# A change to a kernel

A Trainium2 kernel in raw Bass. Each change is traced through the code before it is run; then its result is given, and at the end why.

## The inputs

From the reference program:

~~~python
kernel_name = 'mk_vit_tower_cls_d1_tok_img768_r4_0b9cc5'
~~~

The reference program's inputs, by name, type and shape:

~~~text
x: float32 [16, 3, 96, 96]
cls_tok: float32 [1, 1, 192]
L0_tok_ln_gamma: float32 [3840]
L0_tok_ln_beta: float32 [3840]
L0_tok_W: float32 [192, 3840]
L0_tok_b: float32 [192]
L0_attn_wq: float32 [192, 192]
L0_attn_wk: float32 [192, 192]
L0_attn_wv: float32 [192, 192]
L0_attn_wo: float32 [192, 192]
L0_ffn_Wg: float32 [8, 192]
L0_ffn_bg: float32 [8]
L0_ffn_Wqkv: float32 [576, 192]
L0_ffn_bqkv: float32 [576]
L0_ffn_Wproj: float32 [192, 192]
L0_ffn_bproj: float32 [192]
L0_ffn_A: float32 [8, 16, 192]
L0_ffn_ba: float32 [8, 16]
L0_ffn_Bm: float32 [8, 576, 16]
L0_ffn_bb: float32 [8, 576]
~~~

## The kernel

This version passes the check below. Parts that the changes do not touch are left out, as marked.

~~~python
from contextlib import ExitStack
import concourse.bass as bass
from concourse import mybir
from concourse.alu_op_type import AluOpType as ALU
F32 = mybir.dt.float32
F32R = mybir.dt.float32r
BF16 = mybir.dt.bfloat16
U32 = mybir.dt.uint32
ACT = mybir.ActivationFunctionType
AX_X = mybir.AxisListType.X
P = 128
IMG = 16
CH = 3
GRID = 6
ROWS = 2 * GRID
WINS = GRID + 1
NPATCH = GRID * GRID
SEQ = NPATCH + 1
DIM = 192
HEADS = 12
HD = DIM // HEADS
EXP = 8
RANK = 16
TILES = IMG // 2
SLOT = 64
PDIM = 16 * 16 * 5 * CH
LN_EPS = 1e-5
LIN = DIM + EXP + 1
KB = DIM - P + EXP + 1
HALF = IMG // 2 * NPATCH
PAIR = 4 * HD
SMAX_SCALE = HD ** -0.5
C_ID = 0
C_SELW = C_ID + P
C_SELB = C_SELW + P
C_STACK = C_SELB + P
C_COS = C_STACK + 64
C_SIN = C_COS + HD
C_TOK = C_SIN + HD
C_NTOK = C_TOK + 1
C_ONE = C_NTOK + 1
C_W0 = C_ONE + 1
C_W1 = C_W0 + 1
C_SELS = C_W1 + 1
C_IOTA = C_SELS + 2
C_HALF = C_IOTA + EXP
C_MEAN = C_HALF + TILES
C_MASK = C_MEAN + 1
C_N = C_MASK + 6 * SEQ
# ... lines 50 to 52 left out
L_AR = L_QKV2 + 3 * 3 * DIM
L_P2 = L_AR + 2 * (P + EXP)
L_BAR = L_P2 + 2 * DIM
L_BP = L_BAR + P + EXP
L_N = L_BP + DIM
def vit_tower(nc, x, tokw, tokgb, lnb, cls, lw, con, out):
    with ExitStack() as ctx:
        def sb(name, shape, dt=F32):
            return ctx.enter_context(nc.sbuf_tensor(name, shape, dt))
        def sem(name):
            return ctx.enter_context(nc.semaphore(name))
# ... lines 64 to 68 left out
        win = sb("win", [P, CH, 10, DIM])
        wg = sb("wg", [P, 2, 10, DIM])
        ws = sb("ws", [P, CH, 8, 3 * P], F32R)
        gb = sb("gb", [P, CH * 10, 2])
        brow = sb("brow", [1, DIM + P])
        clsT = sb("clsT", [P, 2])
        cn = sb("cn", [P, C_N])
# ... lines 76 to 78 left out
        rows = sb("rows", [P, DIM])
        wmean = sb("wmean", [P, DIM])
        stT = sb("stT", [P, TILES, P])
        bmrep = sb("bmrep", [P, DIM])
# ... lines 83 to 92 left out
        rt = sb("rt", [P, 8, EXP])
# ... lines 94 to 106 left out
        pso = ctx.enter_context(nc.psum_tensor("pso", [P, 2, 512], F32))
        ppt = ctx.enter_context(nc.psum_tensor("ppt", [P, 2, 512], F32))
        bank = [pso[:, 0, :], pso[:, 1, :], ppt[:, 0, :], ppt[:, 1, :]]
        bank += [ctx.enter_context(nc.psum_tensor(f"bank{i}", [P, 512], F32)) for i in range(4, 8)]
        ident = cn[:, C_ID:C_ID + P]
        identb = mk[:, 0:P]
        maskb = mk[:, P:P + 6 * SEQ]
        d_x = [sem(f"d_x{c}") for c in range(CH)]
        d_w = [sem(f"d_w{c}") for c in range(CH)]
        d_gb, d_cn, d_misc, d_lw, d_out = sem("d_gb"), sem("d_cn"), sem("d_misc"), sem("d_lw"), sem("d_out")
        v_fill = sem("v_fill")
        v_wg = sem("v_wg")
        v_xl = sem("v_xl")
        v_wl = sem("v_wl")
        v_rows = sem("v_rows")
        v_rep = sem("v_rep")
        v_var = sem("v_var")
        v_eT = sem("v_eT")
# ... lines 125 to 138 left out
        a_xh = sem("a_xh")
        a_wh = sem("a_wh")
        a_sq = sem("a_sq")
        a_eT = sem("a_eT")
# ... lines 143 to 155 left out
        p_emb = sem("p_emb")
        p_rows = sem("p_rows")
        p_st = sem("p_st")
        p_sp = sem("p_sp")
        p_rep = sem("p_rep")
# ... lines 161 to 173 left out
        UNITS = 2 * TILES
        def x_bank(u):
            return bank[7 if u < TILES else 4]
        def gv(c):
            return gb[:, 10 * c:10 * c + 10, 0:1].to_broadcast([P, 10, DIM])
        @block.sync
        def _(sp):
            sp.dma_start(gb[:], tokgb).then_inc(d_gb, 16)
            for c in range(CH):
                sp.dma_start(win[:, c], tokw[:, c]).then_inc(d_w[c], 16)
            sp.dma_start(lws[:], lw).then_inc(d_lw, 16)
            for t in range(TILES):
                sp.wait_ge(v_h, TILES + t + 1)
                sp.dma_start(out[t], hid[:, t, :]).then_inc(d_out, 16)
            sp.wait_ge(d_out, 16 * TILES)
        @block.gpsimd
        def _(pool):
            nc.gpsimd.memset(qr[:], 0.0).then_inc(g_fill, 1)
            nc.gpsimd.memset(pr[:], 0.0).then_inc(g_fill, 1)
            nc.gpsimd.memset(pT[:], 0.0).then_inc(g_fill, 1)
            nc.gpsimd.memset(vs[:], 0.0).then_inc(g_fill, 1)
            nc.gpsimd.memset(xn[:], 1.0).then_inc(g_fill, 1)
            pool.wait_ge(d_cn, 16)
            nc.gpsimd.tensor_copy(mk[:, 0:P], cn[:, C_ID:C_ID + P])
            nc.gpsimd.tensor_copy(mk[:, P:P + 6 * SEQ], cn[:, C_MASK:C_N]).then_inc(g_fill, 1)
            pool.wait_ge(d_x[0], 16)
            pool.wait_ge(d_x[1], 16)
            nc.gpsimd.tensor_tensor(xsum[:], xin[:, 0], xin[:, 1], ALU.add).then_inc(g_sum, 1)
            pool.wait_ge(a_sq, 2)
            nc.gpsimd.tensor_tensor(xsq[:, 1], xsq[:, 0], xsq[:, 1], ALU.add).then_inc(g_sum, 1)
            pool.wait_ge(d_x[2], 16)
            pool.wait_ge(g_sum, 1)
            nc.gpsimd.tensor_tensor(xsum[:], xsum[:], xin[:, 2], ALU.add).then_inc(g_sum, 1)
            pool.wait_ge(a_sq, 3)
            pool.wait_ge(g_sum, 2)
            nc.gpsimd.tensor_tensor(xsq[:, 1], xsq[:, 1], xsq[:, 0], ALU.add).then_inc(g_sum, 1)
            pool.wait_ge(v_var, 1)
            nc.gpsimd.tensor_tensor(st[:, 3, :], st[:, 2, :], cn[:, C_HALF:C_HALF + TILES], ALU.pow).then_inc(g_rstd0, 1)
            def root(u):
                pool.wait_ge(v_mv, u + 1)
                if u >= 2:
                    pool.wait_ge(v_xn, u - 1)
                nc.gpsimd.tensor_tensor(mv[:, u % 2, 3:4], mv[:, u % 2, 2:3], cn[:, C_HALF:C_HALF + 1],
                                        ALU.pow).then_inc(g_rstd, 1)
            def rotate(u):
                h = HD // 2
                pool.wait_ge(v_rope, u + 1)
                if u >= 2:
                    pool.wait_ge(p_kt, u - 1)
                nc.gpsimd.tensor_tensor(qr[:, u % 2, :, 0:h], rc[:, :, 0:h], rs[:, :, h:HD], ALU.subtract)
                nc.gpsimd.tensor_tensor(qr[:, u % 2, :, h:HD], rc[:, :, h:HD], rs[:, :, 0:h], ALU.add).then_inc(g_qr, 1)
            def add_bias(u):
                pool.wait_ge(v_xn, u + 1)
                pool.wait_ge(d_lw, 16)
                nc.gpsimd.tensor_tensor(hid[:, u % TILES, :], hid[:, u % TILES, :], lws[:, L_BP:L_BP + DIM],
                                        ALU.add).then_inc(g_bias, 1)
            root(0)
            for u in range(UNITS):
                if u + 1 < UNITS:
                    root(u + 1)
                if u < TILES:
                    rotate(u)
                if TILES <= u + 1 < UNITS:
                    add_bias(u + 1)
        @block.scalar
        def _(act):
            for c in range(CH):
                act.dma_start(xin[:, c], x[:, c]).then_inc(d_x[c], 16)
                if c == 0:
                    act.dma_start(cn[:], con).then_inc(d_cn, 16)
            act.dma_start(brow[:], lnb).then_inc(d_misc, 16)
            act.dma_start(clsT[:], cls).then_inc(d_misc, 16)
            for c in range(CH):
                act.wait_ge(d_x[c], 16)
                nc.scalar.activation(xh[:, c], xin[:, c], ACT.Copy).then_inc(a_xh, 1)
                act.wait_ge(v_wg, c + 1)
                nc.scalar.activation(ws[:, c, :, 0:P], wg[:, c % 2, 0:8, 0:P], ACT.Copy)
                nc.scalar.activation(ws[:, c, :, 2 * P:2 * P + 64], wg[:, c % 2, 0:8, P:DIM], ACT.Copy).then_inc(a_wh, 1)
                if c == 2:
                    act.wait_ge(g_sum, 2)
                nc.scalar.activation(xsq[:, c % 2], xin[:, c], ACT.Square).then_inc(a_sq, 1)
            act.wait_ge(v_fill, 3)
            act.wait_ge(p_st, 1)
            for i in range(2):
                nc.scalar.activation(
                    stT[:, 4 * i:4 * i + 4, :].rearrange("p t (s q) -> p t s q", s=2)[:, :, :, 0:NPATCH],
                    bank[5 + i][:, 0:HALF].rearrange("p (t s q) -> p t s q", t=4, s=2), ACT.Copy).then_inc(a_stT, 1)
            act.wait_ge(p_emb, 1)
            for i in range(2):
                nc.scalar.activation(
                    eT[:, 0, 4 * i:4 * i + 4, :].rearrange("p t (s q) -> p t s q", s=2)[:, :, :, 0:NPATCH],
                    bank[i][:, 0:HALF].rearrange("p (t s q) -> p t s q", t=4, s=2), ACT.Copy).then_inc(a_eT, 1)
            def xt_evac(u):
                act.wait_ge(p_xt, u + 1)
                if u >= 1:
                    act.wait_ge(p_v, u)
                b = x_bank(u)
                nc.scalar.activation(xT[0:64, 1, :], b[0:64, P:2 * P], ACT.Copy)
                nc.scalar.activation(xT[:, 0, :], b[:, 0:P], ACT.Copy).then_inc(a_xt, 1)
            def router_exp(u):
                act.wait_ge(v_lg, u - TILES + 1)
                nc.scalar.activation(rt[:, 2, :], rt[:, 1, :], ACT.Exp, accum_out=rt[:, 3, 0:1]).then_inc(a_re, 1)
            def hw_evac(u):
                act.wait_ge(p_hw, u - TILES + 1)
                nc.scalar.activation(xwT[0:KB, :], bank[5][0:KB, P:2 * P], ACT.Copy)
                nc.scalar.activation(hwT[:], bank[5][:, 0:P], ACT.Copy).then_inc(a_hw, 1)
            def qr_evac(u):
                act.wait_ge(p_qk, u + 1)
                act.wait_ge(p_kt, u - 1)
                nc.scalar.activation(qr[:, u % 2, :, 0:HD], bank[6][:, 0:2 * DIM].rearrange("p (g d) -> p g d", d=HD),
                                     ACT.Copy).then_inc(a_qr, 1)
            def v_evac(u):
                act.wait_ge(g_fill, 4)
                act.wait_ge(p_v, u + 1)
                if u >= 2:
                    act.wait_ge(p_o, u - 1)
                v = vs[:, u % 2].rearrange("p (n s) d -> p n (s d)", s=2)
                for s in range(2):
                    at = s * (32 + HD)
                    e = nc.scalar.activation(v[:, :, at:at + HD], bank[7][:, 0:DIM].rearrange(
                        "p (n s d) -> p n s d", s=2, d=HD)[:, :, s, :], ACT.Copy)
                e.then_inc(a_v, 1)
            def qkt_evac(u):
                act.wait_ge(p_qt, u + 1)
                if u >= 2:
                    act.wait_ge(p_s, u - 1)
                nc.scalar.activation(qT[:, u % 2].rearrange("p b t -> p (b t)"), bank[5][:, 0:3 * P],
                                     ACT.Copy).then_inc(a_qt, 1)
                act.wait_ge(p_kt, u + 1)
                nc.scalar.activation(kT[:, u % 2].rearrange("p b t -> p (b t)"), bank[6][:, 0:3 * P],
                                     ACT.Copy).then_inc(a_kt, 1)
            def exps(u):
                act.wait_ge(v_p, u + 1)
                nc.scalar.activation(pr[:, :, :, 0:SEQ], pr[:, :, :, 0:SEQ], ACT.Exp, scale=SMAX_SCALE).then_inc(a_e, 1)
            def pt_evac(u):
                act.wait_ge(g_fill, 3)
                act.wait_ge(p_pt, u + 1)
                if u >= 1:
                    act.wait_ge(p_o, u)
                nc.scalar.activation(pT[:].rearrange("p (y b) s q -> p y (b s) q", y=2)[:, :, :, 0:SEQ],
                                     ppt[:, :, 0:3 * P].rearrange("p y (g q) -> p y g q", q=SLOT)[:, :, :, 0:SEQ],
                                     ACT.Copy).then_inc(a_pt, 1)
            def o_evac(u):
                act.wait_ge(p_o, u + 1)
                if u >= 1:
                    act.wait_ge(p_pr, u)
                for k, n in ((0, P), (1, 64)):
                    e = nc.scalar.activation(oT[0:n, k, :].rearrange("p (i q) -> p i q", i=2),
                                             ppt[0:n, :, SLOT * k:SLOT * k + SLOT], ACT.Copy)
                e.then_inc(a_ot, 1)
            for u in range(UNITS + 2):
                a, b = u - 1, u - 2
                if u < UNITS:
                    xt_evac(u)
                if 0 <= a < UNITS:
                    qkt_evac(a)
# ... lines 330 to 343 left out
        def _(dve):
            made = [0]
            def mark(ins):
                ins.then_inc(v_self, 1)
                made[0] += 1
                return made[0]
            def after(n):
                dve.wait_ge(v_self, n)
            nc.vector.memset(bank[4][:, 0:DIM], 0.0).then_inc(v_fill, 1)
            nc.vector.memset(bank[5][:, 0:HALF], 0.0)
            nc.vector.memset(bank[6][:, 0:HALF], 0.0).then_inc(v_fill, 1)
            z = mark(nc.vector.memset(stT[:], 0.0))
            nc.vector.memset(eT[:], 0.0).then_inc(v_fill, 1)
            dve.wait_ge(d_gb, 16)
            for c in range(CH):
                dve.wait_ge(d_w[c], 16)
                m = mark(nc.vector.tensor_tensor(wg[:, c % 2], win[:, c], gv(c), ALU.mult))
                after(m)
                for half in range(2):
                    lo, hi = (64, 128) if half == 0 else (0, 64)
                    ctr = wg[lo:hi, c % 2, half:4:2, :]
                    n = mark(nc.vector.tensor_tensor(ctr, ctr, wg[lo:hi, c % 2, 8:10, :], ALU.add))
                after(n)
                nc.vector.tensor_copy(rt[:, 0, 0:1], wg[:, c % 2, 0, 0:1]).then_inc(v_wg, 1)
                dve.wait_ge(a_xh, c + 1)
                nc.vector.tensor_tensor(xl[:, c], xin[:, c], xh[:, c].bitcast(F32), ALU.subtract).then_inc(v_xl, 1)
                dve.wait_ge(a_wh, c + 1)
                nc.vector.tensor_tensor(ws[:, c, :, P:2 * P], wg[:, c % 2, 0:8, 0:P],
                                        ws[:, c, :, 0:P].bitcast(F32), ALU.subtract)
                nc.vector.tensor_tensor(ws[:, c, :, 2 * P + 64:3 * P], wg[:, c % 2, 0:8, P:DIM],
                                        ws[:, c, :, 2 * P:2 * P + 64].bitcast(F32), ALU.subtract).then_inc(v_wl, 1)
            dve.wait_ge(p_rows, 1)
            nc.vector.tensor_copy(rows[:], bank[4][:, 0:DIM]).then_inc(v_rows, 1)
            dve.wait_ge(p_rep, 1)
            nc.vector.tensor_scalar(wmean[:], bank[4][:, 0:DIM], cn[:, C_MEAN:C_MEAN + 1], None, ALU.mult)
            m_rep = mark(nc.vector.tensor_copy(bmrep[:], bank[4][:, DIM:2 * DIM]))
            dve.wait_ge(d_misc, 32)
            after(z)
            cl = eT[:].rearrange("p c t (s q) -> p c t s q", s=2)
            for k in range(2):
                nc.vector.tensor_copy(cl[:, k, :, :, NPATCH],
                                      clsT[:, k:k + 1].unsqueeze(2).to_broadcast([P, TILES, 2]))
            dve.wait_ge(p_emb, 1)
            for i in range(2):
                nc.vector.tensor_copy(cl[:, 1, 4 * i:4 * i + 4, :, 0:NPATCH],
                                      bank[2 + i][:, 0:HALF].rearrange("p (t s q) -> p t s q", t=4, s=2)).then_inc(v_eT, 1)
            dve.wait_ge(p_sp, 1)
            dve.wait_ge(d_cn, 16)
            sp_ = bank[6][:, 0:2 * TILES].rearrange("p (t k) -> p k t", k=2)
            m = mark(nc.vector.tensor_copy(st[:, 0:2, :], sp_))
            after(m)
# ... lines 395 to 397 left out
            after(m)
            nc.vector.tensor_scalar(st[:, 2, :], st[:, 5, :], 0.0, LN_EPS, ALU.max, ALU.add).then_inc(v_var, 1)
            dve.wait_ge(g_rstd0, 1)
            m = mark(nc.vector.tensor_scalar(st[:, 6, :], st[:, 3, :], cn[:, C_TOK:C_TOK + 1],
                                             cn[:, C_NTOK:C_NTOK + 1], ALU.mult, ALU.add))
            after(m)
            after(m_rep)
            def token(u):
                dve.wait_ge(p_ht, u + 1)
                m = mark(nc.vector.scalar_tensor_tensor(hid[:, u, :], bank[5][:, 0:DIM], st[:, 6, u:u + 1],
                                                        bmrep[:], ALU.mult, ALU.add))
                after(m)
            def stats(u):
                if u >= TILES:
                    dve.wait_ge(v_h, u - TILES + 1)
                m = mark(nc.vector.bn_stats(bns[:, u % 2, :], hid[:, u % TILES, :]))
                after(m)
                m = mark(nc.vector.bn_aggr(mv[:, u % 2, 0:2], bns[:, u % 2, :]))
                after(m)
                nc.vector.tensor_scalar(mv[:, u % 2, 2:3], mv[:, u % 2, 1:2], LN_EPS, None, ALU.add).then_inc(v_mv, 1)
            def normalise(u):
                if u == 0:
                    dve.wait_ge(g_fill, 5)
                dve.wait_ge(g_rstd, u + 1)
                if u >= 2:
                    dve.wait_ge(p_xt, u - 1)
                if u >= TILES + 2:
                    dve.wait_ge(p_hw, u - TILES - 1)
                nc.vector.tensor_scalar(xn[:, u % 2, 0:DIM], hid[:, u % TILES, :], mv[:, u % 2, 0:1],
                                        mv[:, u % 2, 3:4], ALU.subtract, ALU.mult).then_inc(v_xn, 1)
            def rope(u):
                if u == 0:
                    dve.wait_ge(g_fill, 1)
                else:
                    dve.wait_ge(g_qr, u)
                dve.wait_ge(p_qk, u + 1)
                src = bank[6][:, 0:2 * DIM].rearrange("p (g d) -> p g d", d=HD)
                cos = cn[:, C_COS:C_COS + HD].unsqueeze(1).to_broadcast([P, 24, HD])
                sin = cn[:, C_SIN:C_SIN + HD].unsqueeze(1).to_broadcast([P, 24, HD])
                nc.vector.tensor_tensor(rc, src, cos, ALU.mult)
                nc.vector.tensor_tensor(rs, src, sin, ALU.mult).then_inc(v_rope, 1)
            def softmax_shift(u):
                dve.wait_ge(g_fill, 2)
                dve.wait_ge(p_s, u + 1)
                if u >= 1:
                    dve.wait_ge(p_pt, u)
                s = pso[:, :, 0:6 * SEQ].rearrange("p y (g k) -> p y g k", k=SEQ)
                m = mark(nc.vector.tensor_reduce(mx[:].rearrange("p (y g) -> p y g", y=2), s, AX_X, ALU.max))
                after(m)
                nc.vector.tensor_tensor(
                    pr[:].rearrange("p (y b) i k -> p y (b i) k", y=2)[:, :, :, 0:SEQ], s,
                    mx[:].rearrange("p (y g) -> p y g", y=2).unsqueeze(3).to_broadcast([P, 2, 6, SEQ]),
                    ALU.subtract).then_inc(v_p, 1)
            def divide(u):
                dve.wait_ge(a_e, u + 1)
                e = pr[:, :, :, 0:SEQ].rearrange("p g i k -> p (g i) k")
                m = mark(nc.vector.tensor_reduce(rec[:, 0, :], e, AX_X, ALU.add))
                after(m)
                m = mark(nc.vector.reciprocal(rec[:, 1, :], rec[:, 0, :]))
                after(m)
                nc.vector.tensor_tensor(e, e, rec[:, 1, :].unsqueeze(2).to_broadcast([P, HEADS, SEQ]),
                                        ALU.mult).then_inc(v_pn, 1)
            def residual(u):
                t = u % TILES
                dve.wait_ge(p_pr, u + 1)
                if u >= TILES:
                    dve.wait_ge(g_bias, u - TILES + 1)
                nc.vector.tensor_tensor(hid[:, t, :], hid[:, t, :], bank[4][:, 0:DIM],
                                        ALU.add).then_inc(v_h, 1)
            def router(u):
                n = u - TILES
# ... lines 469 to 471 left out
                dve.wait_ge(p_ar, n + 1)
                dve.wait_ge(d_lw, 16)
                m = mark(nc.vector.tensor_tensor(hal[:], bank[4][:, 0:P + EXP], lws[:, L_BAR:L_BAR + P + EXP], ALU.add))
                after(m)
                m = mark(nc.vector.max(rt[:, 0, :], lg))
                after(m)
                nc.vector.tensor_scalar(rt[:, 1, :], lg, rt[:, 0, 0:1], None, ALU.subtract).then_inc(v_lg, 1)
                m = mark(nc.vector.max_index(rti[:], rt[:, 0, :], lg))
                after(m)
# ... lines 481 to 492 left out
                nc.vector.tensor_tensor(hw[:].rearrange("p (e r) -> p e r", r=RANK),
                                        hal[:, 0:P].rearrange("p (e r) -> p e r", r=RANK),
                                        xn[:, b, DIM:DIM + EXP].unsqueeze(2).to_broadcast([P, EXP, RANK]),
                                        ALU.mult).then_inc(v_hw, 1)
            token(0)
            stats(0)
            normalise(0)
            for u in range(UNITS + 2):
                a, b = u - 1, u - 2
                if TILES <= u < UNITS:
                    if u + 1 < UNITS:
# ... lines 504 to 520 left out
        def _(pe):
            xhv = xh[:].rearrange("p c (i r m) -> p c i r m", r=ROWS, m=WINS)
            xlv = xl[:].rearrange("p c (i r m) -> p c i r m", r=ROWS, m=WINS)
            def cells(a):
                i0, i1 = (1, GRID) if a == 0 else (0, GRID - 1) if a == 3 else (0, GRID)
                r0 = 2 * i0 - 1 + a
                return i0, i1, slice(r0, r0 + 2 * (i1 - i0) - 1, 2)
            def moving(v, a, half, ih):
                return v[:, 8 * ih:8 * ih + 8, cells(a)[2], half:half + GRID]
            def patches(b, a):
                i0, i1, _ = cells(a)
                return b[:, 0:HALF].rearrange("p (n i j) -> p n i j", i=GRID, j=GRID)[:, :, i0:i1, :]
            pe.wait_ge(v_fill, 1)
            pe.wait_ge(d_gb, 16)
            def row_sums(c):
                for k in range(10):
                    n = 10 * c + k
                    g = n % 4
                    mm = pe.matmul(bank[4][32 * g:32 * g + 2, 0:DIM], gb[:, n, :], win[:, c, k, :],
                                   start=(n < 4), stop=(n >= CH * 10 - 4), tile_position=(0, 32 * g))
                return mm
            for c in range(CH):
                pe.wait_ge(d_w[c], 16)
                mm = row_sums(c)
                if c == CH - 1:
                    mm.then_inc(p_rows, 1)
                pe.wait_ge(v_xl, c + 1)
                pe.wait_ge(v_wl, c + 1)
                order = [*range(8)] if c < CH - 1 else [4, 5, 6, 7, 0, 1, 2, 3]
                for k in order:
                    kind, a2, half = k // 4, (k // 2) % 2, k % 2
                    a = 1 + a2 if kind == 0 else 3 * a2
                    first, last = c == 0 and k == 0, c == CH - 1 and k == order[-1]
                    for part, v, b0 in ((0, xhv, 0), (0, xlv, 0), (1, xhv, 0), (2, xhv, 2), (2, xlv, 2)):
                        for ih in range(2):
                            opens = first and v is xhv and part != 1
                            closes = last and ((part == 1) or (part == 2 and v is xlv))
                            mm = pe.matmul(patches(bank[b0 + ih], a), ws[:, c, k, part * P:(part + 1) * P],
                                           moving(v[:, c], a, half, ih), start=opens, stop=closes)
            mm.then_inc(p_emb, 1)
            pe.wait_ge(v_fill, 2)
            pe.wait_ge(d_cn, 16)
            pe.wait_ge(g_sum, 4)
            planes = [v.rearrange("p (i r m) -> p i r m", r=ROWS, m=WINS) for v in (xsum[:], xsq[:, 1])]
            for n, a in enumerate((1, 0, 3, 2)):
                for ih in range(2):
                    for g in range(4):
                        half = g % 2
                        w = C_ONE if a in (0, 3) else C_W0 + half
                        mm = pe.matmul(patches(bank[5 + ih][32 * g:32 * g + 1, :], a), cn[:, w:w + 1],
                                       moving(planes[g // 2], a, half, ih), start=(n == 0), stop=(n == 3),
                                       tile_position=(0, 32 * g))
            mm.then_inc(p_st, 1)
            pe.wait_ge(v_rows, 1)
            pe.wait_ge(d_misc, 32)
            pe.matmul(bank[4][:, 0:DIM], cn[:, C_SELW:C_SELW + P], rows[:], start=True, stop=True)
            pe.matmul(bank[4][:, DIM:2 * DIM], cn[:, C_SELB:C_SELB + P], rows[:], start=True, stop=False)
            pe.matmul(bank[4][:, DIM:2 * DIM], brow[:, DIM:DIM + P], brow[:, 0:DIM],
                      start=False, stop=True).then_inc(p_rep, 1)
            pe.wait_ge(a_stT, 2)
            for t in range(TILES):
                mm = pe.matmul(bank[6][:, 2 * t:2 * t + 2], stT[:, t, :], cn[:, C_SELS:C_SELS + 2], start=True, stop=True)
            mm.then_inc(p_sp, 1)
            pe.wait_ge(a_eT, 2)
            pe.wait_ge(v_eT, 2)
            pe.wait_ge(d_lw, 16)
            def embed_token(u):
                if u >= 2:
                    pe.wait_ge(a_qt, u - 1)
                pe.transpose(bank[5][:, 0:P], eT[:, 0, u, :], ident)
                pe.matmul(bank[5][:, P:DIM], eT[:, 1, u, :], cn[:, C_STACK:C_STACK + 64], start=False, stop=False,
                          skip_group_check=True)
                pe.matmul(bank[5][:, 0:DIM], stT[:, u, :], wmean[:], start=False, stop=True,
                          skip_group_check=True).then_inc(p_ht, 1)
            def x_transpose(u):
                pe.wait_ge(v_xn, u + 1)
                if u >= TILES:
                    pe.wait_ge(v_h, u - 2)
                elif u >= 1:
                    pe.wait_ge(a_v, u)
                b = x_bank(u)
                pe.transpose(b[:, 0:P], xn[:, u % 2, 0:P], ident)
                pe.transpose(b[0:64, P:2 * P], xn[:, u % 2, P:DIM], ident).then_inc(p_xt, 1)
            def qk_rotary(u):
                w = lws[:, L_QKV1:L_O1].rearrange("p (k n) -> p k n", k=2)
                pe.wait_ge(a_xt, u + 1)
                if u >= 1:
                    pe.wait_ge(a_kt, u)
                pe.matmul(bank[6][:, 0:2 * DIM], xT[:, 0, :], w[:, 0, 0:2 * DIM], start=True, stop=False)
                pe.matmul(bank[6][:, 0:2 * DIM], xT[0:64, 1, :], w[0:64, 1, 0:2 * DIM],
                          start=False, stop=True).then_inc(p_qk, 1)
            def values(u):
                w = lws[:, L_QKV1:L_O1].rearrange("p (k n) -> p k n", k=2)
                if u >= 1:
                    pe.wait_ge(a_v, u)
                pe.matmul(bank[7][:, 0:DIM], xT[:, 0, :], w[:, 0, 2 * DIM:3 * DIM], start=True, stop=False)
                pe.matmul(bank[7][:, 0:DIM], xT[0:64, 1, :], w[0:64, 1, 2 * DIM:3 * DIM],
                          start=False, stop=True).then_inc(p_v, 1)
            def low_rank(u):
                pe.wait_ge(a_xt, u + 1)
                w = lws[:, L_AR:L_P2].rearrange("p (k n) -> p k n", k=2)
                pe.matmul(bank[4][:, 0:P + EXP], xT[:, 0, :], w[:, 0], start=True, stop=False)
                pe.matmul(bank[4][:, 0:P + EXP], xT[0:64, 1, :], w[0:64, 1], start=False, stop=True).then_inc(p_ar, 1)
            def qk_direct(u):
                pe.wait_ge(a_kt, u)
                pe.matmul(bank[6][:, 0:2 * DIM], xT[:, 0, :], lws[:, L_QKV2:L_QKV2 + 2 * DIM], start=True, stop=False)
            def v_direct(u):
                pe.wait_ge(a_v, u)
                pe.matmul(bank[7][:, 0:DIM], xT[:, 0, :], lws[:, L_QKV2 + 2 * DIM:L_QKV2 + 3 * DIM],
                          start=True, stop=False)
            def qk_biased(u):
                pe.wait_ge(a_hw, u - TILES + 1)
                pe.matmul(bank[6][:, 0:2 * DIM], xwT[0:KB, :], lws[0:KB, L_QKV2 + 3 * DIM:L_QKV2 + 5 * DIM],
                          start=False, stop=False)
            def qkv_experts(u):
                w = lws[:, L_QKV2:L_AR].rearrange("p (k n) -> p k n", k=3)
                pe.matmul(bank[6][:, 0:2 * DIM], hwT[:], w[:, 2, 0:2 * DIM], start=False, stop=True).then_inc(p_qk, 1)
                pe.matmul(bank[7][:, 0:DIM], xwT[0:KB, :], w[0:KB, 1, 2 * DIM:3 * DIM], start=False, stop=False)
                pe.matmul(bank[7][:, 0:DIM], hwT[:], w[:, 2, 2 * DIM:3 * DIM], start=False, stop=True).then_inc(p_v, 1)
            def hw_transpose(u):
                pe.wait_ge(v_hw, u - TILES + 1)
                pe.wait_ge(a_qt, u)
                pe.transpose(bank[5][:, 0:P], hw[:], ident)
                pe.transpose(bank[5][0:KB, P:2 * P], xn[:, u % 2, P:LIN], ident).then_inc(p_hw, 1)
            def qk_transpose(u):
                if u < TILES:
                    pe.wait_ge(g_qr, u + 1)
                else:
                    pe.wait_ge(a_qr, u - TILES + 1)
                q = qr[:, u % 2].rearrange("p (k b g) d -> p k b (g d)", k=2, b=3)
                if u + 1 < TILES:
                    pe.wait_ge(v_xn, u + 2)
                for b in range(3):
                    mm = pe.transpose(bank[5][:, b * P:(b + 1) * P], q[:, 0, b, :], ident)
                mm.then_inc(p_qt, 1)
                for b in range(3):
                    mm = pe.transpose(bank[6][:, b * P:(b + 1) * P], q[:, 1, b, :], ident)
                mm.then_inc(p_kt, 1)
            def scores(u):
                pe.wait_ge(a_qt, u + 1)
                pe.wait_ge(a_kt, u + 1)
                if u >= 1:
                    pe.wait_ge(v_p, u)
                masked = u < TILES
                if masked:
                    pe.wait_ge(g_fill, 6)
                    for y in range(2):
                        pe.matmul(bank[y][:, 0:6 * SEQ], identb, maskb, start=True, stop=True,
                                  skip_group_check=True)
                for b in range(3):
                    for i in range(2):
                        for r in range(4):
                            y, s = r // 2, r % 2
                            col = (2 * b + i) * SEQ
                            mm = pe.matmul(bank[y][SLOT * s:SLOT * s + SLOT, col:col + SEQ],
                                           qT[32 * r:32 * r + 32, u % 2, b, SLOT * i:SLOT * i + SLOT],
                                           kT[32 * r:32 * r + 32, u % 2, b, SLOT * i:SLOT * i + SEQ],
                                           start=not masked, stop=True,
                                           tile_position=(32 * r, SLOT * s), skip_group_check=True)
                mm.then_inc(p_s, 1)
            def p_transpose(u):
                pe.wait_ge(v_pn, u + 1)
                if u >= 1:
                    pe.wait_ge(a_ot, u)
                for g in range(6):
                    mm = pe.transpose(bank[2 + g // 3][:, (g % 3) * P:(g % 3) * P + P],
                                      pr[:, g].rearrange("p i k -> p (i k)"), ident)
                mm.then_inc(p_pt, 1)
            def attend(u):
                pe.wait_ge(a_pt, u + 1)
                pe.wait_ge(a_v, u + 1)
                for g in range(6):
                    y, b = g // 3, g % 3
                    c, k = g % 4, g // 4
                    for s in range(2):
                        for i in range(2):
                            mm = pe.matmul(bank[2 + i][32 * c:32 * c + 32, SLOT * k:SLOT * k + SLOT],
                                           vs[SLOT * i:SLOT * i + SLOT, u % 2, 4 * b + 2 * y + s, :],
                                           pT[SLOT * i:SLOT * i + SLOT, g, s, :],
                                           start=(s == 0), stop=(s == 1), tile_position=(SLOT * i, 32 * c))
                mm.then_inc(p_o, 1)
            def project(u):
                pe.wait_ge(a_ot, u + 1)
                if u >= 1:
                    pe.wait_ge(v_h, u)
                if TILES <= u + 2 < UNITS:
                    pe.wait_ge(v_lg, u + 3 - TILES)
                at = L_O1 if u < TILES else L_P2
                for k, n in ((0, P), (1, 64)):
                    mm = pe.matmul(bank[4][:, 0:DIM], oT[0:n, k, :], lws[0:n, at + k * DIM:at + (k + 1) * DIM],
                                   start=(k == 0), stop=(k == 1))
                mm.then_inc(p_pr, 1)
            embed_token(0)
            for u in range(UNITS + 2):
                a, b = u - 1, u - 2
                layer1, layer2 = u < TILES, TILES <= u < UNITS
                if u < UNITS:
                    x_transpose(u)
                if 0 <= a < UNITS:
                    qk_transpose(a)
# ... lines 721 to 723 left out
                    low_rank(u)
                if 0 <= a < UNITS:
                    scores(a)
                if u + 1 < TILES:
                    embed_token(u + 1)
                if layer1:
                    qk_rotary(u)
# ... lines 731 to 744 left out
def shape_constants():
# ... lines 746 to 755 left out
    c[:, C_STACK:C_STACK + 64] = np.tile(np.eye(64), (2, 1))
# ... lines 757 to 759 left out
    c[:, C_COS:C_COS + HD] = np.tile(np.cos(ang), (1, 2))
    c[:, C_SIN:C_SIN + HD] = np.tile(np.sin(ang), (1, 2))
# ... lines 762 to 768 left out
    for s in range(2):
        c[SLOT * s:SLOT * s + SEQ, C_MASK:C_N] = np.tile(hidden, (1, 6))
    return c
def kernel(**inputs):
# ... lines 773 to 781 left out
    def tok_tiles(w):
        w = w.reshape(-1, 2, 8, 16, 5, CH)
        t = np.zeros((2, 8, 8, CH, 10, w.shape[0]), np.float32)
        copy = {(0, 0): 1, (1, 1): 2, (0, 1): 3, (1, 0): 4}
        for k in range(8):
            kind, a2, half = k // 4, (k // 2) % 2, k % 2
            row = 1 + a2 if kind == 0 else 3 * a2
            s = w[:, row % 2, :, :, copy[(row // 2, half)], :].reshape(-1, 8, 2, 8, CH)
            t[:, :, :, :, k] = s.transpose(2, 1, 3, 4, 0)
        for a2 in range(2):
# ... lines 792 to 794 left out
    tokw = tok_tiles(a["L0_tok_W"])
    tokgb = tok_tiles(np.stack([a["L0_tok_ln_gamma"], a["L0_tok_ln_beta"]])).reshape(P, CH * 10, 2)
    cls = np.zeros((P, 2), np.float32)
    cls[:, 0] = a["cls_tok"].reshape(DIM)[:P]
    cls[:DIM - P, 1] = a["cls_tok"].reshape(DIM)[P:]
    lnb = np.zeros((1, DIM + P), np.float32)
# ... lines 801 to 803 left out
    def put(at, w):
        n = w.shape[1]
        lw[:, at:at + n] = w[:P]
        lw[:w.shape[0] - P, at + n:at + 2 * n] = w[P:]
# ... lines 808 to 823 left out
    args = [nc.dram_tensor(k, v.shape, mybir.dt.from_np(v.dtype), kind="ExternalInput").ap() for k, v in arrays.items()]
    out = nc.dram_tensor("out", (TILES, P, DIM), F32, kind="ExternalOutput").ap()
# ... lines 826 to 830 left out
~~~

## The check

Each version is built for the chip and then run in the instruction-level simulator with its race detector on. The run must end, and the outputs must be finite and agree with the reference within bounds. A version can fail by a data race, a semaphore race, a deadlock, NaN or inf, wrong values, a read of memory that it has not written, or a refusal by the build. The simulator fills memory that was never written with NaN and refuses most reads of bytes that still belong to an earlier tile.

## Change 1, to the kernel above

~~~diff
--- before.py
+++ after.py
@@ -112,7 +112,7 @@
         identb = mk[:, 0:P]
         maskb = mk[:, P:P + 6 * SEQ]
         d_x = [sem(f"d_x{c}") for c in range(CH)]
-        d_w = [sem(f"d_w{c}") for c in range(CH)]
+        d_w = [[sem(f"d_w{c}_outer"), sem(f"d_w{c}_centre")] for c in range(CH)]
         d_gb, d_cn, d_misc, d_lw, d_out = sem("d_gb"), sem("d_cn"), sem("d_misc"), sem("d_lw"), sem("d_out")
         v_fill = sem("v_fill")
         v_wg = sem("v_wg")
@@ -174,13 +174,16 @@
         UNITS = 2 * TILES
         def x_bank(u):
             return bank[7 if u < TILES else 4]
-        def gv(c):
-            return gb[:, 10 * c:10 * c + 10, 0:1].to_broadcast([P, 10, DIM])
         @block.sync
         def _(sp):
             sp.dma_start(gb[:], tokgb).then_inc(d_gb, 16)
             for c in range(CH):
-                sp.dma_start(win[:, c], tokw[:, c]).then_inc(d_w[c], 16)
+                sp.dma_start(win[:, c, 0:4], tokw[:, c, 0:4]).then_inc(d_w[c][0], 16)
+                sp.dma_start(win[:, c, 4:10], tokw[:, c, 4:10]).then_inc(d_w[c][1], 16)
+                if c == 0:
+                    sp.dma_start(cn[:], con).then_inc(d_cn, 16)
+            sp.dma_start(brow[:], lnb).then_inc(d_misc, 16)
+            sp.dma_start(clsT[:], cls).then_inc(d_misc, 16)
             sp.dma_start(lws[:], lw).then_inc(d_lw, 16)
             for t in range(TILES):
                 sp.wait_ge(v_h, TILES + t + 1)
@@ -239,27 +242,34 @@
         def _(act):
             for c in range(CH):
                 act.dma_start(xin[:, c], x[:, c]).then_inc(d_x[c], 16)
-                if c == 0:
-                    act.dma_start(cn[:], con).then_inc(d_cn, 16)
-            act.dma_start(brow[:], lnb).then_inc(d_misc, 16)
-            act.dma_start(clsT[:], cls).then_inc(d_misc, 16)
-            for c in range(CH):
+            def x_high(c):
                 act.wait_ge(d_x[c], 16)
                 nc.scalar.activation(xh[:, c], xin[:, c], ACT.Copy).then_inc(a_xh, 1)
-                act.wait_ge(v_wg, c + 1)
-                nc.scalar.activation(ws[:, c, :, 0:P], wg[:, c % 2, 0:8, 0:P], ACT.Copy)
-                nc.scalar.activation(ws[:, c, :, 2 * P:2 * P + 64], wg[:, c % 2, 0:8, P:DIM], ACT.Copy).then_inc(a_wh, 1)
+            def w_high(c, part):
+                k = slice(4 * part, 4 * part + 4)
+                act.wait_ge(v_wg, 2 * c + part + 1)
+                nc.scalar.activation(ws[:, c, k, 0:P], wg[:, c % 2, k, 0:P], ACT.Copy)
+                nc.scalar.activation(ws[:, c, k, 2 * P:2 * P + 64], wg[:, c % 2, k, P:DIM], ACT.Copy).then_inc(a_wh, 1)
+            def square(c):
+                act.wait_ge(d_x[c], 16)
                 if c == 2:
                     act.wait_ge(g_sum, 2)
                 nc.scalar.activation(xsq[:, c % 2], xin[:, c], ACT.Square).then_inc(a_sq, 1)
+            x_high(0)
+            for c in range(CH):
+                w_high(c, 0)
+                square(c)
+                if c + 1 < CH:
+                    x_high(c + 1)
+                w_high(c, 1)
             act.wait_ge(v_fill, 3)
             act.wait_ge(p_st, 1)
             for i in range(2):
                 nc.scalar.activation(
                     stT[:, 4 * i:4 * i + 4, :].rearrange("p t (s q) -> p t s q", s=2)[:, :, :, 0:NPATCH],
                     bank[5 + i][:, 0:HALF].rearrange("p (t s q) -> p t s q", t=4, s=2), ACT.Copy).then_inc(a_stT, 1)
-            act.wait_ge(p_emb, 1)
-            for i in range(2):
+            def embed_evac(i):
+                act.wait_ge(p_emb, i + 1)
                 nc.scalar.activation(
                     eT[:, 0, 4 * i:4 * i + 4, :].rearrange("p t (s q) -> p t s q", s=2)[:, :, :, 0:NPATCH],
                     bank[i][:, 0:HALF].rearrange("p (t s q) -> p t s q", t=4, s=2), ACT.Copy).then_inc(a_eT, 1)
@@ -321,9 +331,12 @@
                     e = nc.scalar.activation(oT[0:n, k, :].rearrange("p (i q) -> p i q", i=2),
                                              ppt[0:n, :, SLOT * k:SLOT * k + SLOT], ACT.Copy)
                 e.then_inc(a_ot, 1)
+            embed_evac(0)
+            xt_evac(0)
+            embed_evac(1)
             for u in range(UNITS + 2):
                 a, b = u - 1, u - 2
-                if u < UNITS:
+                if 0 < u < UNITS:
                     xt_evac(u)
                 if 0 <= a < UNITS:
                     qkt_evac(a)
@@ -355,40 +368,52 @@
             z = mark(nc.vector.memset(stT[:], 0.0))
             nc.vector.memset(eT[:], 0.0).then_inc(v_fill, 1)
             dve.wait_ge(d_gb, 16)
-            for c in range(CH):
-                dve.wait_ge(d_w[c], 16)
-                m = mark(nc.vector.tensor_tensor(wg[:, c % 2], win[:, c], gv(c), ALU.mult))
-                after(m)
-                for half in range(2):
-                    lo, hi = (64, 128) if half == 0 else (0, 64)
-                    ctr = wg[lo:hi, c % 2, half:4:2, :]
-                    n = mark(nc.vector.tensor_tensor(ctr, ctr, wg[lo:hi, c % 2, 8:10, :], ALU.add))
-                after(n)
-                nc.vector.tensor_copy(rt[:, 0, 0:1], wg[:, c % 2, 0, 0:1]).then_inc(v_wg, 1)
+            def w_scale(c, part):
+                k = slice(0, 4) if part == 0 else slice(4, 10)
+                n = k.stop - k.start
+                dve.wait_ge(d_w[c][part], 16)
+                if c >= 2:
+                    dve.wait_ge(a_wh, 2 * (c - 2) + part + 1)
+                g = gb[:, 10 * c + k.start:10 * c + k.stop, 0:1].to_broadcast([P, n, DIM])
+                m = nc.vector.tensor_tensor(wg[:, c % 2, k], win[:, c, k], g, ALU.mult)
+                if part == 1:
+                    after(mark(m))
+                    for half in range(2):
+                        lo, hi = (64, 128) if half == 0 else (0, 64)
+                        ctr = wg[lo:hi, c % 2, 4 + half:8:2, :]
+                        m = nc.vector.tensor_tensor(ctr, ctr, wg[lo:hi, c % 2, 8:10, :], ALU.add)
+                m.then_inc(v_wg, 1)
+            def w_low(c, part):
+                k = slice(4 * part, 4 * part + 4)
+                dve.wait_ge(a_wh, 2 * c + part + 1)
+                nc.vector.tensor_tensor(ws[:, c, k, P:2 * P], wg[:, c % 2, k, 0:P], ws[:, c, k, 0:P].bitcast(F32),
+                                        ALU.subtract)
+                nc.vector.tensor_tensor(ws[:, c, k, 2 * P + 64:3 * P], wg[:, c % 2, k, P:DIM],
+                                        ws[:, c, k, 2 * P:2 * P + 64].bitcast(F32), ALU.subtract).then_inc(v_wl, 1)
+            def x_low(c):
                 dve.wait_ge(a_xh, c + 1)
                 nc.vector.tensor_tensor(xl[:, c], xin[:, c], xh[:, c].bitcast(F32), ALU.subtract).then_inc(v_xl, 1)
-                dve.wait_ge(a_wh, c + 1)
-                nc.vector.tensor_tensor(ws[:, c, :, P:2 * P], wg[:, c % 2, 0:8, 0:P],
-                                        ws[:, c, :, 0:P].bitcast(F32), ALU.subtract)
-                nc.vector.tensor_tensor(ws[:, c, :, 2 * P + 64:3 * P], wg[:, c % 2, 0:8, P:DIM],
-                                        ws[:, c, :, 2 * P:2 * P + 64].bitcast(F32), ALU.subtract).then_inc(v_wl, 1)
-            dve.wait_ge(p_rows, 1)
-            nc.vector.tensor_copy(rows[:], bank[4][:, 0:DIM]).then_inc(v_rows, 1)
-            dve.wait_ge(p_rep, 1)
-            nc.vector.tensor_scalar(wmean[:], bank[4][:, 0:DIM], cn[:, C_MEAN:C_MEAN + 1], None, ALU.mult)
-            m_rep = mark(nc.vector.tensor_copy(bmrep[:], bank[4][:, DIM:2 * DIM]))
+            w_scale(0, 0)
+            for c in range(CH):
+                x_low(c)
+                w_low(c, 0)
+                w_scale(c, 1)
+                if c + 1 < CH:
+                    w_scale(c + 1, 0)
+                w_low(c, 1)
             dve.wait_ge(d_misc, 32)
             after(z)
             cl = eT[:].rearrange("p c t (s q) -> p c t s q", s=2)
             for k in range(2):
                 nc.vector.tensor_copy(cl[:, k, :, :, NPATCH],
                                       clsT[:, k:k + 1].unsqueeze(2).to_broadcast([P, TILES, 2]))
-            dve.wait_ge(p_emb, 1)
-            for i in range(2):
-                nc.vector.tensor_copy(cl[:, 1, 4 * i:4 * i + 4, :, 0:NPATCH],
-                                      bank[2 + i][:, 0:HALF].rearrange("p (t s q) -> p t s q", t=4, s=2)).then_inc(v_eT, 1)
+            dve.wait_ge(p_rows, 1)
+            nc.vector.tensor_copy(rows[:], bank[4][:, 0:DIM]).then_inc(v_rows, 1)
+            dve.wait_ge(d_cn, 16)
+            dve.wait_ge(p_rep, 1)
+            nc.vector.tensor_scalar(wmean[:], bank[4][:, 0:DIM], cn[:, C_MEAN:C_MEAN + 1], None, ALU.mult)
+            m_rep = mark(nc.vector.tensor_copy(bmrep[:], bank[4][:, DIM:2 * DIM]))
             dve.wait_ge(p_sp, 1)
-            dve.wait_ge(d_cn, 16)
             sp_ = bank[6][:, 0:2 * TILES].rearrange("p (t k) -> p k t", k=2)
             m = mark(nc.vector.tensor_copy(st[:, 0:2, :], sp_))
             after(m)
@@ -402,6 +427,10 @@
                                              cn[:, C_NTOK:C_NTOK + 1], ALU.mult, ALU.add))
             after(m)
             after(m_rep)
+            def embed_low(i):
+                dve.wait_ge(p_emb, i + 1)
+                nc.vector.tensor_copy(cl[:, 1, 4 * i:4 * i + 4, :, 0:NPATCH],
+                                      bank[2 + i][:, 0:HALF].rearrange("p (t s q) -> p t s q", t=4, s=2)).then_inc(v_eT, 1)
             def token(u):
                 dve.wait_ge(p_ht, u + 1)
                 m = mark(nc.vector.scalar_tensor_tensor(hid[:, u, :], bank[5][:, 0:DIM], st[:, 6, u:u + 1],
@@ -494,9 +523,11 @@
                                         hal[:, 0:P].rearrange("p (e r) -> p e r", r=RANK),
                                         xn[:, b, DIM:DIM + EXP].unsqueeze(2).to_broadcast([P, EXP, RANK]),
                                         ALU.mult).then_inc(v_hw, 1)
+            embed_low(0)
             token(0)
             stats(0)
             normalise(0)
+            embed_low(1)
             for u in range(UNITS + 2):
                 a, b = u - 1, u - 2
                 if TILES <= u < UNITS:
@@ -533,33 +564,72 @@
             pe.wait_ge(v_fill, 1)
             pe.wait_ge(d_gb, 16)
             def row_sums(c):
+                pe.wait_ge(d_w[c][0], 16)
+                pe.wait_ge(d_w[c][1], 16)
                 for k in range(10):
                     n = 10 * c + k
                     g = n % 4
                     mm = pe.matmul(bank[4][32 * g:32 * g + 2, 0:DIM], gb[:, n, :], win[:, c, k, :],
                                    start=(n < 4), stop=(n >= CH * 10 - 4), tile_position=(0, 32 * g))
                 return mm
-            for c in range(CH):
-                pe.wait_ge(d_w[c], 16)
-                mm = row_sums(c)
-                if c == CH - 1:
-                    mm.then_inc(p_rows, 1)
+            HIGH = ((0, xhv, 0),)
+            X_LOW = ((0, xlv, 0),)
+            W_LOW = ((2, xhv, 2), (2, xlv, 2), (1, xhv, 0))
+            def windows(c, k, ih, passes):
+                kind, a2, half = k // 4, (k // 2) % 2, k % 2
+                a = 1 + a2 if kind == 1 else 3 * a2
+                for part, v, b0 in passes:
+                    opens = c == 0 and k == 0 and v is xhv and part != 1
+                    closes = c == CH - 1 and k == 7 and (part == 1 or (part == 2 and v is xlv))
+                    mm = pe.matmul(patches(bank[b0 + ih], a), ws[:, c, k, part * P:(part + 1) * P],
+                                   moving(v[:, c], a, half, ih), start=opens, stop=closes, skip_group_check=True)
+                return mm
+            def wait_high(c, part):
+                pe.wait_ge(a_xh, c + 1)
+                pe.wait_ge(a_wh, 2 * c + part + 1)
+            def wait_low(c, part):
                 pe.wait_ge(v_xl, c + 1)
-                pe.wait_ge(v_wl, c + 1)
-                order = [*range(8)] if c < CH - 1 else [4, 5, 6, 7, 0, 1, 2, 3]
-                for k in order:
-                    kind, a2, half = k // 4, (k // 2) % 2, k % 2
-                    a = 1 + a2 if kind == 0 else 3 * a2
-                    first, last = c == 0 and k == 0, c == CH - 1 and k == order[-1]
-                    for part, v, b0 in ((0, xhv, 0), (0, xlv, 0), (1, xhv, 0), (2, xhv, 2), (2, xlv, 2)):
+                pe.wait_ge(v_wl, 2 * c + part + 1)
+            wait_high(0, 0)
+            for k in range(4):
+                for ih in range(2):
+                    windows(0, k, ih, HIGH)
+            pe.wait_ge(v_xl, 1)
+            for k in range(4):
+                for ih in range(2):
+                    windows(0, k, ih, X_LOW)
+            row_sums(0)
+            wait_low(0, 0)
+            for k in range(4):
+                for ih in range(2):
+                    windows(0, k, ih, W_LOW)
+            for c in range(2):
+                for part in range(2):
+                    if (c, part) == (0, 0):
+                        continue
+                    wait_high(c, part)
+                    wait_low(c, part)
+                    for k in range(4 * part, 4 * part + 4):
                         for ih in range(2):
-                            opens = first and v is xhv and part != 1
-                            closes = last and ((part == 1) or (part == 2 and v is xlv))
-                            mm = pe.matmul(patches(bank[b0 + ih], a), ws[:, c, k, part * P:(part + 1) * P],
-                                           moving(v[:, c], a, half, ih), start=opens, stop=closes)
-            mm.then_inc(p_emb, 1)
+                            windows(c, k, ih, HIGH + X_LOW + W_LOW)
+                mm = row_sums(c + 1)
+            mm.then_inc(p_rows, 1)
+            def last_channel(ks, ih):
+                for k in ks:
+                    wait_high(2, k // 4)
+                    wait_low(2, k // 4)
+                    mm = windows(2, k, ih, HIGH + X_LOW + W_LOW)
+                return mm
+            last_channel(range(0, 2), 0)
+            pe.wait_ge(d_cn, 16)
+            pe.wait_ge(v_rows, 1)
+            pe.wait_ge(d_misc, 32)
+            pe.matmul(bank[4][:, 0:DIM], cn[:, C_SELW:C_SELW + P], rows[:], start=True, stop=True)
+            pe.matmul(bank[4][:, DIM:2 * DIM], cn[:, C_SELB:C_SELB + P], rows[:], start=True, stop=False)
+            pe.matmul(bank[4][:, DIM:2 * DIM], brow[:, DIM:DIM + P], brow[:, 0:DIM],
+                      start=False, stop=True).then_inc(p_rep, 1)
+            last_channel(range(2, 4), 0)
             pe.wait_ge(v_fill, 2)
-            pe.wait_ge(d_cn, 16)
             pe.wait_ge(g_sum, 4)
             planes = [v.rearrange("p (i r m) -> p i r m", r=ROWS, m=WINS) for v in (xsum[:], xsq[:, 1])]
             for n, a in enumerate((1, 0, 3, 2)):
@@ -571,20 +641,15 @@
                                        moving(planes[g // 2], a, half, ih), start=(n == 0), stop=(n == 3),
                                        tile_position=(0, 32 * g))
             mm.then_inc(p_st, 1)
-            pe.wait_ge(v_rows, 1)
-            pe.wait_ge(d_misc, 32)
-            pe.matmul(bank[4][:, 0:DIM], cn[:, C_SELW:C_SELW + P], rows[:], start=True, stop=True)
-            pe.matmul(bank[4][:, DIM:2 * DIM], cn[:, C_SELB:C_SELB + P], rows[:], start=True, stop=False)
-            pe.matmul(bank[4][:, DIM:2 * DIM], brow[:, DIM:DIM + P], brow[:, 0:DIM],
-                      start=False, stop=True).then_inc(p_rep, 1)
+            last_channel(range(4, 6), 0)
             pe.wait_ge(a_stT, 2)
             for t in range(TILES):
                 mm = pe.matmul(bank[6][:, 2 * t:2 * t + 2], stT[:, t, :], cn[:, C_SELS:C_SELS + 2], start=True, stop=True)
             mm.then_inc(p_sp, 1)
-            pe.wait_ge(a_eT, 2)
-            pe.wait_ge(v_eT, 2)
-            pe.wait_ge(d_lw, 16)
+            last_channel(range(6, 8), 0).then_inc(p_emb, 1)
             def embed_token(u):
+                pe.wait_ge(a_eT, 1 + u // 4)
+                pe.wait_ge(v_eT, 1 + u // 4)
                 if u >= 2:
                     pe.wait_ge(a_qt, u - 1)
                 pe.transpose(bank[5][:, 0:P], eT[:, 0, u, :], ident)
@@ -606,6 +671,8 @@
                 pe.wait_ge(a_xt, u + 1)
                 if u >= 1:
                     pe.wait_ge(a_kt, u)
+                else:
+                    pe.wait_ge(v_var, 1)
                 pe.matmul(bank[6][:, 0:2 * DIM], xT[:, 0, :], w[:, 0, 0:2 * DIM], start=True, stop=False)
                 pe.matmul(bank[6][:, 0:2 * DIM], xT[0:64, 1, :], w[0:64, 1, 0:2 * DIM],
                           start=False, stop=True).then_inc(p_qk, 1)
@@ -661,6 +728,9 @@
                 pe.wait_ge(a_kt, u + 1)
                 if u >= 1:
                     pe.wait_ge(v_p, u)
+                else:
+                    pe.wait_ge(a_eT, 2)
+                    pe.wait_ge(v_eT, 2)
                 masked = u < TILES
                 if masked:
                     pe.wait_ge(g_fill, 6)
@@ -710,11 +780,17 @@
                     mm = pe.matmul(bank[4][:, 0:DIM], oT[0:n, k, :], lws[0:n, at + k * DIM:at + (k + 1) * DIM],
                                    start=(k == 0), stop=(k == 1))
                 mm.then_inc(p_pr, 1)
+            last_channel(range(0, 2), 1)
             embed_token(0)
+            last_channel(range(2, 6), 1)
+            x_transpose(0)
+            last_channel(range(6, 8), 1).then_inc(p_emb, 1)
+            embed_token(1)
+            pe.wait_ge(d_lw, 16)
             for u in range(UNITS + 2):
                 a, b = u - 1, u - 2
                 layer1, layer2 = u < TILES, TILES <= u < UNITS
-                if u < UNITS:
+                if 0 < u < UNITS:
                     x_transpose(u)
                 if 0 <= a < UNITS:
                     qk_transpose(a)
@@ -724,7 +800,7 @@
                     low_rank(u)
                 if 0 <= a < UNITS:
                     scores(a)
-                if u + 1 < TILES:
+                if 0 < u and u + 1 < TILES:
                     embed_token(u + 1)
                 if layer1:
                     qk_rotary(u)
@@ -785,7 +861,7 @@
         copy = {(0, 0): 1, (1, 1): 2, (0, 1): 3, (1, 0): 4}
         for k in range(8):
             kind, a2, half = k // 4, (k // 2) % 2, k % 2
-            row = 1 + a2 if kind == 0 else 3 * a2
+            row = 1 + a2 if kind == 1 else 3 * a2
             s = w[:, row % 2, :, :, copy[(row // 2, half)], :].reshape(-1, 8, 2, 8, CH)
             t[:, :, :, :, k] = s.transpose(2, 1, 3, 4, 0)
         for a2 in range(2):
~~~

### Trace

1. The hunks, in order.
 - `d_w` becomes six semaphores, `_outer` and `_centre` per channel.
 - `gv` goes. Sync issues `win` in plane groups 0:4 and 4:10, then `cn` after channel 0, and `brow` and `clsT` before `lws`.
 - Scalar: `x_high`, `w_high(c, part)`, `square` are interleaved; `a_wh` counts to 6; `embed_evac(i)` waits `p_emb` i+1; `xt_evac(0)` leaves the loop.
 - Vector: `w_scale` and `w_low` by half channel, `x_low` by whole channel; `v_wg` and `v_wl` count to 6; `rows`, `wmean`, `bmrep` follow the `cl` copies; `embed_low(i)` surrounds `token(0)`.
 - Tensor: `windows` and `last_channel` fill banks 0 to 3; `row_sums`, the rep matmuls (bank 4), the statistics (banks 5, 6) and `p_sp` sit between them; `x_transpose(0)` and `embed_token(1)` move ahead of the loop; new waits in `qk_rotary(0)` and `scores(0)`.
 - Host: `row = 1 + a2 if kind == 1 else 3 * a2`.

2. DMAs. Each `d_w[c][part]` has one DMA and is awaited at 16. `d_misc` has two and is awaited only at 32, so no partial count is mistaken for one DMA. `d_cn` has one; its users are Pool (`pool.wait_ge(d_cn, 16)`), Vector (now before `wmean`) and Tensor (before `C_SELW`). Tensor reads no `cn` byte earlier, since `row_sums` uses `gb` and `win`. Scalar reads neither `cn` nor `brow`. `row_sums` waits both halves of `d_w[c]`. Closed.

3. Plane numbering. Kind 0 is now rows 0 and 3, kind 1 rows 1 and 2. Host `row` and device `a = 1 + a2 if kind == 1 else 3 * a2` agree for all k. The centre planes 8:10 used to be added to `half:4:2` and now go to `4 + half:8:2`: planes 4, 6 on partitions 64:128 and 5, 7 on 0:64. Those are a=1, 2, the same rows as before. `tok_tiles` is partly left out at the centre fill, which the diff does not alter. `gb` passes through the same function, so `row_sums` pairs correctly.

4. Scale and split counts. Vector runs `w_scale` in the order (0,0), (0,1), (1,0), (1,1), (2,0), (2,1), giving `v_wg` 1 to 6; Scalar's `w_high` waits 2c+part+1 in that order. `a_wh` and then `v_wl` follow the same order. Trip c=0: `x_low(0)` needs `a_xh` 1 (Scalar's first activation), `w_low(0,0)` needs `a_wh` 1, `w_low(0,1)` needs `a_wh` 2, which needs only `v_wg` 2, already given. Trip c=1: `a_wh` 3, then 4 after `square(1)` and `x_high(2)`. Trip c=2: `a_wh` 6 comes after `square(2)`, which waits `g_sum` 2; Pool gives that after `a_sq` 2, from `square(1)`. No cycle.

5. Is `wg` overwritten early? `w_scale(2,0)` writes slot 0 planes 0:4 after `a_wh` 1, `w_high(0,0)`'s read. `w_scale(2,1)` waits `a_wh` 2, the read of planes 4:8. Vector's own readers `w_low(0,0)` and `w_low(0,1)` come earlier in its strict FIFO, with an `after(mark(m))` of `w_scale(0,1)` and of `w_scale(1,1)` respectively between. Closed.

6. Only the second centre add increments `v_wg`. Does that cover the first add, on partitions 64:128? Both are on Vector's queue, which the Trainium skill's PSUM page calls strict FIFO; its VectorE page adds that the next op, if held, does not start until the pipe empties after an op. The adds touch disjoint partitions. The multiply before them, which they do read, is awaited by `after(mark(m))`. `w_low` reads `wg` only after `a_wh`, itself behind `v_wg`. Each add's two SBUF inputs start in one quadrant.

7. Opening matmul in banks 0 to 3. At c=0, k=0, `a` is 0, and `cells(0)` gives i 1 to 5, 240 of 288 columns. The i=0 columns are first written by k=2, a=3, with `start=False`. Do they gather old bytes? The Trainium skill's PSUM page says a first matmul clears bits for the whole 2 KiB bank over the quadrants written, and a later one overwrites where the bit is clear, adding elsewhere, per element. M is 128, so all quadrants are cleared. `HIGH` opens banks 0 and 1 once each; `(2, xhv, 2)` opens banks 2 and 3 once each; `X_LOW` and part 1 never open. i=5 is covered from k=0. `embed_token` already depends on the same rule: `start=False` at `P:DIM` after a transpose of `0:P`. The check is skipped by `skip_group_check=True`. All columns are right.

8. Products. Each k gets high×xh, high×xl, low×xh into banks 0/1 and part 2 with xh and xl into banks 2/3, the same five as before. c=0 k 0 to 3 use three sweeps, the rest `HIGH + X_LOW + W_LOW`; (0,0) is skipped in the loop, so there is no duplicate. Channel 2, ih=0 takes ranges 0:2, 2:4, 4:6, 6:8; ih=1 takes 0:2, 2:6, 6:8. Complete. `row_sums` runs for 0, 1, 2, and `p_rows` follows the third.

9. Middle section. Tensor's `v_rows` wait needs Vector past `w_low(2,1)` and `p_rows`, both free of later Tensor work. Bank 4 is rewritten only after `v_rows`. The statistics wait `v_fill` 2 and `g_sum` 4; Scalar then evacuates banks 5, 6 (`a_stT` 2) before the `p_sp` matmuls overwrite bank 6. Vector proceeds `p_rep`, `p_sp`, `v_var`, `g_rstd0`, then `embed_low(0)` on `p_emb` 1, which Tensor raises right after `p_sp` and `last_channel(range(6, 8), 0)`. No circle.

10. `p_emb` 1 sits on the last ih=0 matmul, and matmuls complete in program order, so banks 0 and 2 are finished. Scalar and Vector then read banks 0 and 2 while Tensor writes 1 and 3: no shared bank. `v_eT` 1 follows the `cl` copies and `wmean` on Vector, so `embed_token(0)` finds `eT` and `wmean` written; `stT` is behind `a_stT` 2.

11. Does `embed_token(1)` overwrite bank 5 under `token(0)`? It has no `a_qt` wait at u=1. `x_transpose(0)` before it has `pe.wait_ge(v_xn, u + 1)`, and `v_xn` 1 follows `token(0)`'s `after(m)`. Closed. It reads `eT` slot 1, inside the first half, with counts of 1 sufficient; u=4 waits for 2.

12. Cross waits there: `v_xn` 1 needs `p_ht` 1, Pool's `root(0)` and `g_fill` 5, none needing `p_emb` 2. Scalar's `xt_evac(0)` needs `p_xt` 1, which precedes `p_emb` 2. `embed_evac(1)` and `embed_low(1)` then go. Loops skip u=0 for both moved calls, and `embed_token(2)` still runs at u=1, with bank 5 freed by `v_xn` 2.

13. Later bank owners. `qk_rotary(0)` writes bank 6 after `v_var` 1, past the `sp_` copy. `scores(0)` writes banks 0, 1 after `a_eT` 2 and `v_eT` 2; `p_transpose(0)` on banks 2, 3 follows `v_pn`, later still. Bank 4's `bmrep` read precedes `v_eT`. `d_lw` is awaited before the loop, ahead of every `lws` matmul. Parts of the Tensor and Vector loops are left out and unchanged.

14. Weighing: no fault was found. The riskiest new access is the partial opening write of banks 0 to 3, closed by `start=opens` clearing the whole bank; next is `embed_token(1)` on bank 5, closed by the `v_xn` wait in `x_transpose(0)`. The forecast is that the version passes.

Verdict before the run: it passes the check (chance of passing: 88 in 100).

### Result

The version passed the check.

## Why change 1 passed

A near version read memory that it had not written, or went out of bounds:

~~~text
RuntimeError: Attempt to read data for sbuf tensor ws (id: 13) accessed memory that's partially uninitialized
~~~

From that version to this one (the hunks that bear on the fault; 7 others are left out):

~~~diff
--- before.py
+++ after.py
@@ -571,6 +573,7 @@
                                    start=(n < 4), stop=(n >= CH * 10 - 4), tile_position=(0, 32 * g))
                 return mm
-            HIGH = ((0, xhv, 0), (2, xhv, 2))
-            LOW = ((0, xlv, 0), (2, xlv, 2), (1, xhv, 0))
+            HIGH = ((0, xhv, 0),)
+            X_LOW = ((0, xlv, 0),)
+            W_LOW = ((2, xhv, 2), (2, xlv, 2), (1, xhv, 0))
             def windows(c, k, ih, passes):
                 kind, a2, half = k // 4, (k // 2) % 2, k % 2
@@ -592,10 +595,13 @@
                 for ih in range(2):
                     windows(0, k, ih, HIGH)
-            pe.wait_ge(d_w[0], 32)
+            pe.wait_ge(v_xl, 1)
+            for k in range(4):
+                for ih in range(2):
+                    windows(0, k, ih, X_LOW)
             row_sums(0)
             wait_low(0, 0)
             for k in range(4):
                 for ih in range(2):
-                    windows(0, k, ih, LOW)
+                    windows(0, k, ih, W_LOW)
             for c in range(2):
                 for part in range(2):
~~~

The easiest place to break is the early sweep of channel 0, which starts multiplying before Vector has made the low halves of the weights. Part 2 of `ws`, columns `2 * P` to `3 * P`, has two writers. Scalar's `w_high` fills the first 64 columns, and Vector's `w_low` fills `2 * P + 64:3 * P`. The sweep after `wait_high(0, 0)` waits only for `a_xh` and `a_wh`, so it may read part 0 alone.

`HIGH = ((0, xhv, 0),)` keeps to that. `X_LOW` also reads part 0, after `pe.wait_ge(v_xl, 1)`. Parts 2 and 1 sit in `W_LOW`, issued after `wait_low(0, 0)`, which waits for `v_wl` 1.

The near version had `HIGH = ((0, xhv, 0), (2, xhv, 2))` in that first sweep, ahead of `wait_low(0, 0)`. Half of the part 2 operand then had no ordered writer, which matches "ws (id: 13) accessed memory that's partially uninitialized". The message names the tensor but no instruction, so the part 2 matmul at c = 0, k = 0 is the likely reader. The deciding rule, that every byte of a matmul operand (here `ws`, not a transpose's) must be written before it is read, comes from the check. The writers and waits come from the code.

On a chip. No chip run of this version is shown, and a pass in the simulator leaves that open.

The trace in hindsight. The forecast was right, but no step makes the deciding comparison. Step 4 checks the counts and step 8 counts the products, yet neither sets the columns of each `ws` part against the wait before its sweep. Step 14 names the partial opening write as the riskiest access, while the near run failed on part 2 of `ws`.

Step 12 is false in "with bank 5 freed by `v_xn` 2". After that wait `qk_transpose(0)` writes bank 5 again, and `embed_token(2)` is held by `pe.wait_ge(a_qt, u - 1)`, value 1.

Step 4 is false in "which needs only `v_wg` 2". Scalar must first pass `square(0)` and `x_high(1)`, hence `d_x[1]`.

The pass settles the partial opening in the simulator only. Step 3 leaned on the partly left-out `tok_tiles`.

To carry over. When a matmul sweep is moved ahead of some of its producers, list the writer of every column range in each operand slice and match each writer to a wait before that sweep. A slice that packs a high and a low half needs both writers covered by the waits before the sweep.
